# Perceiver layer: cross attention, latent self-attention, top-two mixture of eight experts

A Trainium2 kernel in raw Bass, and a series of changes to it. Each change is traced through the code, then its result is given.

The kernel keeps its activations in the SBUF buffer `X` as 16 tiles of eight batch entries and passes them through cross attention, self-attention in `attend`, and the expert layer in `mix_experts`. In the expert layer every compute engine runs its own `slots(t)` stream, and slot t also completes work of tile t - 1. The tensor engine runs `first` and `second` for eight experts, the scalar engine runs `gelu`, `half_tangent` and `scaled`, and the vector engine normalises, picks two experts and collects results. The Pool engine runs `spread`, `gather` and `finish`, and `keep` on the sync engine stores `Xo`. Ordering, within one engine as well as between engines, comes from semaphores, most of whose counts grow by a fixed amount per tile.

## The inputs

The reference program's inputs, by name, type and shape:

~~~text
x: float32 [128, 32, 128]
ctx_1024: float32 [128, 257, 128]
fside_SxS2_0: float32 [32, 257]
L0_attn_Wq: float32 [128, 128]
L0_attn_bq: float32 [128]
L0_attn_Wk: float32 [128, 128]
L0_attn_bk: float32 [128]
L0_attn_Wv: float32 [128, 128]
L0_attn_bv: float32 [128]
L0_attn_Wo: float32 [128, 128]
L0_attn_bo: float32 [128]
L0_ffn_gate_w: float32 [128, 8]
L0_ffn_w1: float32 [8, 128, 256]
L0_ffn_b1: float32 [8, 256]
L0_ffn_w2: float32 [8, 256, 128]
L0_ffn_b2: float32 [8, 128]
L0_ffn_ln_g: float32 [8, 128]
L0_ffn_ln_b: float32 [8, 128]
~~~

## The kernel

This version passes the check below. Parts that the changes do not touch are left out, as marked.

~~~python
from contextlib import ExitStack
import concourse.bass as bass
from concourse import mybir
F32 = mybir.dt.float32
I32 = mybir.dt.int32
U32 = mybir.dt.uint32
ALU = mybir.AluOpType
ACT = mybir.ActivationFunctionType
AX = mybir.AxisListType
B, L, D = 128, 32, 128
S = 257
H, DK = 16, 8
NE, F = 8, 256
EPS_LN, EPS_EXPERT = 1e-5, 1e-6
SCALE = float(DK) ** -0.5
P = 128
NQ, HQ = 4, 4
TB = 8
HB = TB // 2
T = B // TB
KT = 2
STEPS = 2 * TB
HSTEPS = STEPS // 2
DECAY = -0.25
MASKED = -1.0e30
def perceiver_layer(nc, x, ctx, fmask, Wq, bq, Wk, bk, Wv, bv, Wo, bo, gate_w, w1, b1, w2, b2, ln_g, ln_b, out, stages=3):
    with ExitStack() as es:
        def sb(name, shape, dt=F32):
            return es.enter_context(nc.sbuf_tensor(name, shape, dt))
        def sem(name):
            return es.enter_context(nc.semaphore(name))
# ... lines 32 to 40 left out
        X = sb("X", [P, T, 2 * D])
# ... lines 42 to 46 left out
        with ExitStack() as s0:
            fm = s0.enter_context(nc.sbuf_tensor("fm", [L, S], F32))
            ps0 = s0.enter_context(nc.psum_tensor("ps0", [P, 512], F32))
            block = s0.enter_context(nc.Block())
            @block.sync
            def _(sp):
                sp.dma_start(fm[:, :], fmask).then_inc(setup_in, 16)
# ... lines 54 to 79 left out
            def _(dve):
# ... lines 81 to 84 left out
                dve.tensor_scalar(own_scaled[:, :, :, :], own_of[:, :, :].unsqueeze(3).to_broadcast([P, 2, HQ, L]), SCALE, None,
                                  ALU.mult).then_inc(dve_set, 1)
                dve.tensor_tensor(hh_of[:, :], own_of[:, 0, :], own_of[:, 1, :], ALU.add).then_inc(dve_set, 1)
                dve.wait_ge(dve_set, 3)
                dve.tensor_scalar(hh_scaled[:, :, :], hh_of[:, :].unsqueeze(2).to_broadcast([P, HQ, L]), SCALE, None,
                                  ALU.mult).then_inc(dve_set, 1)
                dve.wait_ge(pe_set, 1)
                for u in range(2):
# ... lines 93 to 97 left out
        with ExitStack() as s1:
            def sb1(name, shape, dt=F32):
                return s1.enter_context(nc.sbuf_tensor(name, shape, dt))
            def ps1(name, shape):
                return s1.enter_context(nc.psum_tensor(name, shape, F32))
            def sem1(name):
                return s1.enter_context(nc.semaphore(name))
            V = sb1("V", [P, TB, KT, D])
# ... lines 106 to 119 left out
            E = sb1("E", [P, 2, HB * NQ, S])
# ... lines 121 to 127 left out
            SC = [ps1(f"SC{i}", [P, 2, 512]) for i in range(2)]
            ETP = [ps1(f"ETP{i}", [P, 512]) for i in range(2)]
            AV = ps1("AV", [P, HB, HQ * L])
            MISC = ps1("MISC", [P, 512])
            KTP = MISC[:, 0:S]
            TURN = MISC[:, 0:P]
# ... lines 134 to 151 left out
                def load_ctx(t, k):
                    sp.dma_start(V[:, 2 * k:2 * k + 2, :, :].rearrange("p b k c -> p b (k c)"),
                                 ctx[bass.ds(TB * t + 2 * k, 2), 0:KT * P, :].rearrange("b (p k) c -> p b (k c)", p=P)
                                 ).then_inc(ctx_in[k], 16)
                def load_last(t, h):
                    b0 = TB * t + HB * h
                    sp.dma_start(last_row[0:1, h, :, :], ctx[bass.ds(b0, HB), S - 1, :].unsqueeze(0)).then_inc(last_in[h], 16)
                    for j in range(HB):
                        sp.dma_start(last_rep[NQ * j:NQ * j + NQ, h, :],
                                     ctx[bass.ds(b0 + j, 1), S - 1, :].to_broadcast([NQ, D])).then_inc(last_in[h], 16)
                def load_x(t, h):
                    sp.dma_start(xh[:, h, :], x[bass.ds(TB * t + HB * h, HB), :, :].rearrange("b l c -> (b l) c")).then_inc(x_in[h], 16)
# ... lines 164 to 193 left out
            def _(pool):
# ... lines 195 to 197 left out
                def half(t, h, first=False):
# ... lines 199 to 204 left out
                    for u in range(2):
                        i = pool.tensor_tensor(
                            Qbd[:, h, u, :, :].rearrange("p j (q l) -> p j q l", q=HQ),
                            Qt[:, :].rearrange("p (j l) -> p j l", j=HB).unsqueeze(2).to_broadcast([P, HB, HQ, L]),
                            own_scaled[:, u, :, :].unsqueeze(1).to_broadcast([P, HB, HQ, L]), ALU.mult)
                    i.then_inc(q_bd, 1)
                    pool.wait_ge(last_in[h], 16 * (HB + 1) * (t + 1))
                    if not first:
                        pool.wait_ge(av_full, m - 1)
                    for j in range(HB):
                        i = pool.tensor_tensor(last_bd[:, h, j, :], last_rep[:, h, :], last_sel[:, j, :], ALU.mult)
                    i.then_inc(last_bd_set, 1)
                for h in range(2):
# ... lines 218 to 221 left out
            def run_tiles(steps, eng):
                steps(0, True, False)
                with eng.Fori(1, T - 1) as t:
                    steps(t, False, False)
                steps(T - 1, False, True)
            @block.tensor
            def _(pe):
                def turn_keys(t, j, first=False):
# ... lines 230 to 232 left out
                    if not first:
                        pe.wait_ge(kt_sb, b)
                        if j % HB == 2 and not (isinstance(t, int) and t == 0 and j == 2):
                            pe.wait_ge(lastt_sb, 2 * t + j // HB)
                    if j % HB == 0:
# ... lines 238 to 241 left out
                def turn_queries(t, h, first=False):
                    m = 2 * t + h
                    pe.wait_ge(xn_sb, m + 1)
                    if not first:
                        pe.wait_ge(kt_sb, HB * m)
                    pe.transpose(TURN, xn[:, :], ident[:, :]).then_inc(qt_ps, 1)
# ... lines 248 to 282 left out
                def turn_last(t, h, final=False):
                    m = 2 * t + h
                    if not final:
                        pe.wait_ge(kt_sb, HB * m + HB + 2)
                    pe.transpose(TURN[0:HB * NQ, :], E[:, h, :, S - 1], ident[:, :]).then_inc(lastt_ps, 1)
# ... lines 288 to 295 left out
                def turn_out(t, h):
                    pe.wait_ge(o_c, 2 * t + h + 1)
                    for j in range(HB):
                        i = pe.transpose(AV[:, j, :], O_c[:, j, :], ident[:, :])
                    i.then_inc(o_ps, 1)
                def back(t, s, lag):
                    return (t, s - lag) if s >= lag else (t - 1, s + STEPS - lag)
                def lagging(t, s):
                    fresh = isinstance(t, int) and t == 0
                    if not (fresh and s < 2):
                        tt, ss = back(t, s, 2)
# ... lines 307 to 344 left out
            def _(act):
                def keep_keys(t, j, first=False):
                    b = TB * t + j
                    act.wait_ge(kt_ps, b + 1)
                    if not first:
                        act.wait_ge(sc_ps, 2 * (b - 3))
                    act.activation(Kt[:, j % 4, :], KTP, ACT.Copy).then_inc(kt_sb, 1)
                def keep_queries(t, h, first=False):
                    m = 2 * t + h
                    act.wait_ge(qt_ps, m + 1)
                    if not first:
                        act.wait_ge(q_bd, m)
                    act.activation(Qt[:, :], TURN, ACT.Copy).then_inc(qt_sb, 1)
# ... lines 358 to 368 left out
                def keep_sums(t, h):
                    act.wait_ge(av_full, 2 * t + h + 1)
                    act.activation(O_c[:, :, :], AV[:, :, :], ACT.Copy).then_inc(o_c, 1)
                def steps(t, fresh, final):
                    for s in range(STEPS):
# ... lines 374 to 379 left out
                        if s % HSTEPS == 5 and not (final and s >= HSTEPS):
                            keep_queries(t if s < HSTEPS else t + 1, 1 if s < HSTEPS else 0)
                        if s % HSTEPS == 3 and not (fresh and s < HSTEPS):
                            keep_sums(t if s >= HSTEPS else t - 1, 0 if s >= HSTEPS else 1)
                keep_queries(0, 0, first=True)
                keep_keys(0, 0, first=True)
# ... lines 386 to 388 left out
            def _(dve):
# ... lines 390 to 400 left out
                def normalise2(t, h, first=False):
                    m = 2 * t + h
                    dve.wait_ge(rs, m + 1)
                    if not first:
                        dve.wait_ge(qt_ps, m)
                    dve.tensor_scalar(xn[:, :], xh[:, h, :], xmv[:, 0:1], xrs[:, 0:1], ALU.subtract, ALU.mult).then_inc(xn_sb, 1)
                def maxima(t, s, first=False):
                    n = STEPS * t + s
# ... lines 409 to 412 left out
                def keep_probs(t, s, first=False):
# ... lines 414 to 417 left out
                    dve.tensor_tensor(Et[:, s % 4, :, :, :].rearrange("p u k c -> p (u k c)"), ETP[s % 2][:, :],
                                      mask_T[:, :, :, :].rearrange("p u k c -> p (u k c)"), ALU.mult).then_inc(et_sb, 1)
                def keep_last(t, h):
                    m = 2 * t + h
                    dve.wait_ge(lastt_ps, m + 1)
                    if not (isinstance(t, int) and t == 0 and h == 0):
                        dve.wait_ge(av_full, m)
                    dve.tensor_tensor(last_Et[:, :], TURN[0:HB * NQ, :], mask_last[:, :], ALU.mult).then_inc(lastt_sb, 1)
                def invert(t, h):
                    m = 2 * t + h
                    dve.reciprocal(rden[:, :], den[:, h, :]).then_inc(rden_set, 1)
                def own_outputs(t, h):
                    m = 2 * t + h
                    dve.wait_ge(o_ps, m + 1)
                    dve.wait_ge(rden_set, m + 1)
                    if not (isinstance(t, int) and t == 0):
                        if h == 0:
                            dve.wait_ge(o_t, t)
                    for q in range(HQ):
                        r = slice(32 * q, 32 * q + 32)
                        i = dve.tensor_tensor(
                            O_n[r, :, HB * NQ * h:HB * NQ * (h + 1)].rearrange("p d u -> p u d"),
                            AV[r, :, :].rearrange("p j (g c) -> p (j g) c", g=NQ)[:, :, DK * q:DK * q + DK],
                            rden[r, :].unsqueeze(2).to_broadcast([32, HB * NQ, DK]), ALU.mult)
                    i.then_inc(o_n, 1)
                def add_tile(t):
                    dve.wait_ge(o_n, 2 * t + 2)
                    dve.transpose(O_t[:, :, :].rearrange("p d l -> p (d l)"), O_n[:, :, :].rearrange("p d u -> p (d u)")).then_inc(o_t, 1)
                    dve.wait_ge(o_t, t + 1)
                    xt = X[:, t, :] if isinstance(t, int) else X[:, bass.ds(t, 1), :].rearrange("p a c -> p (a c)")
                    dve.tensor_tensor(xt.rearrange("p (l d) -> p l d", d=DK), O_t[:, :, :].rearrange("p d l -> p l d"),
                                      xt.rearrange("p (l d) -> p l d", d=DK), ALU.add).then_inc(x1, 1)
                def back(t, s, lag):
                    return (t, s - lag) if s >= lag else (t - 1, s + STEPS - lag)
                def steps(t, fresh, final):
                    for s in range(STEPS):
# ... lines 454 to 457 left out
                        if not (fresh and s < HSTEPS):
# ... lines 459 to 466 left out
                            if s == 5:
                                add_tile(tt)
                        q = (t, 1) if s < HSTEPS else (t + 1, 0)
                        if not (final and s >= HSTEPS):
                            if s % HSTEPS == 2:
# ... lines 472 to 493 left out
def attend(nc, es, X, ident, hh_of, hh_scaled, Wq, bq, Wk, bk, Wv, bv, Wo, bo):
    with ExitStack() as s2:
        def sb(name, shape, dt=F32):
            return s2.enter_context(nc.sbuf_tensor(name, shape, dt))
        def ps(name, shape):
            return s2.enter_context(nc.psum_tensor(name, shape, F32))
        def sem(name):
            return s2.enter_context(nc.semaphore(name))
        W = {n: sb(f"W{n}", [P, D]) for n in "qkvo"}
# ... lines 503 to 526 left out
        E = sb("E2", [P, 2, HB * NQ, L])
# ... lines 528 to 533 left out
        PA = ps("PA", [P, 512])
        PV = [ps(f"PV{h}", [P, HB, D]) for h in range(2)]
        PS = [ps(f"PS{h}", [P, 512]) for h in range(2)]
        PE_ = [ps(f"PE{h}", [P, HB, HQ * L]) for h in range(2)]
        PY = ps("PY", [P, 2 * D])
# ... lines 539 to 541 left out
            def _(sp):
                for n, src in zip("qkvo", (Wq, Wk, Wv, Wo)):
                    sp.dma_start(W[n][:, :], src).then_inc(w_in, 16)
                for i, src in enumerate((bq, bk, bv)):
                    sp.dma_start(brow[i:i + 1, :], src.unsqueeze(0)).then_inc(w_in, 16)
                sp.dma_start(bo_row[:, :], bo.unsqueeze(0)).then_inc(w_in, 16)
# ... lines 548 to 576 left out
            def _(act):
                act.wait_ge(set_dve, 2)
                act.activation(lag_ln[:, :], lag[:, :], ACT.Ln).then_inc(set_act, 1)
                act.wait_ge(set_act, 1)
                act.activation(lag_ln[:, :], lag_ln[:, :], ACT.Copy, scale=DECAY).then_inc(set_act, 1)
# ... lines 582 to 599 left out
        def tile_of(t):
            return X[:, t, :] if isinstance(t, int) else X[:, bass.ds(t, 1), :].rearrange("p a c -> p (a c)")
        def run(body, eng):
            body(0, True)
            with eng.Fori(1, T - 1) as t:
                body(t, True)
            body(T - 1, False)
        def later(t):
            return not (isinstance(t, int) and t == 0)
        with nc.Block() as block:
            @block.vector
            def _(dve):
# ... lines 612 to 623 left out
                def norm(t):
                    dve.wait_ge(n_rs, t + 1)
                    if later(t):
                        dve.wait_ge(xt_ps, t)
                    xt = tile_of(t)
                    for e in range(2):
                        i = dve.tensor_scalar(xn[:, e, :], xt[:, e * D:(e + 1) * D], mv[:, e, 0:1], rs[:, e:e + 1],
                                              ALU.subtract, ALU.mult)
                    i.then_inc(n_xn, 1)
                def softmax_front(t, h):
# ... lines 634 to 650 left out
                def own(t, h):
# ... lines 652 to 655 left out
                    dve.tensor_tensor(Oc[:, :, HB * h:HB * h + HB, :].rearrange("p a b g -> p b a g"),
                                      PE_[h][:, :, :].rearrange("p j (a g) -> p j a g", g=NQ),
                                      hh_wide[:, :, :].rearrange("p q a -> p (q a)").unsqueeze(1).unsqueeze(3).to_broadcast(
                                          [P, HB, HQ * TB, NQ]), ALU.mult).then_inc(o_sb, 1)
                def add(t):
                    dve.wait_ge(y_ps, t + 1)
                    dve.wait_ge(xb, t + 1)
                    dve.tensor_tensor(tile_of(t), PY[:, :], Xb[:, :], ALU.add).then_inc(x2, 1)
# ... lines 664 to 685 left out
            def _(pool):
                def front(t):
# ... lines 688 to 690 left out
                    pool.tensor_tensor(Qbd[:, :, :, :], Qt[:, :, :].unsqueeze(2).to_broadcast([P, TB, HQ, L]),
                                       hh_scaled[:, :, :].unsqueeze(1).to_broadcast([P, TB, HQ, L]), ALU.mult).then_inc(q_bd, 1)
                def normalise(t, h):
                    m = 2 * t + h
# ... lines 695 to 697 left out
                    pool.tensor_tensor(En[:, h, :, :], E[:, h, :, :], sm[:, h, :].unsqueeze(2).to_broadcast([P, HB * NQ, L]),
                                       ALU.mult).then_inc(en_sb, 1)
                def power(t):
                    pool.wait_ge(n_var, t + 1)
                    if later(t):
                        pool.wait_ge(n_xn, t)
                    pool.tensor_tensor(rs[:, :], var[:, :], neg_half[:, :], ALU.pow).then_inc(n_rs, 1)
# ... lines 705 to 729 left out
                def turned(t):
                    act.wait_ge(xt_ps, t + 1)
                    if later(t):
                        act.wait_ge(v_ps[1], t)
                    for e in range(2):
                        i = act.activation(xT[:, :, 16 * e:16 * e + 16].rearrange("p b (q g) -> p q b g", q=HQ),
                                           PA[:, e * P:(e + 1) * P].rearrange("p (q b g) -> p q b g", q=HQ, b=TB), ACT.Copy)
                    i.then_inc(xt_sb, 1)
                def repeated(t):
                    act.wait_ge(xt_sb, t + 1)
                    act.activation(xT4[:, :, :, :], xT[:, :, :].unsqueeze(2).to_broadcast([P, TB, NQ, L]), ACT.Copy).then_inc(xt4_sb, 1)
# ... lines 741 to 762 left out
                def exponentials(t, h):
                    act.wait_ge(d_sb, 2 * t + h + 1)
                    flat = E[:, h, :, :].rearrange("p u s -> p (u s)")
                    act.activation(flat, flat, ACT.Exp).then_inc(e_sb, 1)
# ... lines 767 to 800 left out
                def project(t):
                    pe.wait_ge(xt_sb, t + 1)
                    rhs = xT[:, :, :].rearrange("p b l -> p (b l)")
                    pe.matmul(PA[:, 0:256], W["q"][:, :], rhs, start=True, stop=True)
                    pe.matmul(PA[:, 256:512], W["k"][:, :], rhs, start=True, stop=True).then_inc(qk_ps, 1)
# ... lines 806 to 834 left out
                def weigh(t, h):
                    m = 2 * t + h
                    pe.wait_ge(et_sb, m + 1)
                    pe.wait_ge(v_bd[h], t + 1)
                    for j in range(HB):
                        i = pe.matmul(PE_[h][:, j, :], Vbd[:, HB * h + j, :], Et[:, h, j, :], start=True, stop=True)
                    i.then_inc(o_ps, 1)
# ... lines 842 to 869 left out
def mix_experts(nc, es, X, ident, gate_w, w1, b1, w2, b2, ln_g, ln_b, out):
    with ExitStack() as s3:
        def sb(name, shape, dt=F32):
            return s3.enter_context(nc.sbuf_tensor(name, shape, dt))
        def ps(name, shape):
            return s3.enter_context(nc.psum_tensor(name, shape, F32))
        def sem(name):
            return s3.enter_context(nc.semaphore(name))
        FH = F // P
        NP = NE // 2
        G = sb("G3", [P, NE])
# ... lines 881 to 896 left out
        XB = sb("XB", [P, NE, 2, D])
# ... lines 898 to 904 left out
        hot = sb("hot", [P, 2, 2, NE])
        wt = sb("wt", [P, 2, NE])
        w_kept = sb("w_kept", [P, 2, NE // 2])
        wT = sb("wT", [NE, 2 * P])
        hid = sb("hid", [P, 2, FH, 2 * P])
        Z = sb("Z", [P, NP, 4, D])
# ... lines 911 to 917 left out
        Y = sb("Y", [P, 2, 4, D])
        U = sb("U", [P, 2, 4, D])
# ... lines 920 to 922 left out
        PH = [ps(f"PH{i}", [P, FH, 2 * P]) for i in range(2)]
        PO = [ps(f"PO{i}", [P, 4, D]) for i in range(2)]
        PA = ps("PA3", [P, 512])
        PW = ps("PW3", [P, 512])
        PB = ps("PB3", [P, 2 * D])
        w_in, set_pool, set_pe, set_dve = sem("w_in3"), sem("set_pool3"), sem("set_pe3"), sem("set_dve3")
        n_stat, n_mv, n_var, n_rs, n_xn = sem("n_stat3"), sem("n_mv3"), sem("n_var3"), sem("n_rs3"), sem("n_xn3")
        xt_ps, xt_sb, xb_sb = sem("xt_ps3"), sem("xt_sb3"), sem("xb_sb3")
        g_ps, g_sb, t_max, t_idx, t_gap, t_th, t_pr, t_hot, w_sb = (sem(n) for n in (
            "g_ps", "g_sb", "t_max", "t_idx", "t_gap", "t_th", "t_pr", "t_hot", "w_sb"))
        wt_ps, wt_sb, b_ps = sem("wt_ps3"), sem("wt_sb3"), sem("b_ps3")
        h_ps, h_sb, o_ps = sem("h_ps3"), sem("h_sb3"), sem("o_ps3")
        z_sb, z_st, z_m, z_v, z_r, z_s, z_b, y_sb, u_sb, acc_sb = (sem(n) for n in (
            "z_sb", "z_st", "z_m", "z_v", "z_r", "z_s", "z_b", "y_sb3", "u_sb3", "acc_sb"))
        x_b, r1, x3 = sem("x_b"), sem("r1"), sem("x3")
        stored = sem("stored")
        def tile_of(t):
            return X[:, t, :] if isinstance(t, int) else X[:, bass.ds(t, 1), :].rearrange("p a c -> p (a c)")
        def later(t):
            return not (isinstance(t, int) and t == 0)
        def run(slots, eng):
            slots(0)
            slots(1)
            with eng.Fori(2, T - 1) as t:
                slots(t)
            slots(T - 1)
# ... lines 949 to 961 left out
            def keep(t):
                sp.wait_ge(x3, t + 1)
                for q in range(HQ):
                    sp.dma_start(out[bass.ds(TB * t, TB), :, :].rearrange("b (g q e) c -> q b g (e c)", g=NQ, q=HQ)[q],
                                 Xo[32 * q:32 * q + 32, :]).then_inc(stored, 16)
# ... lines 967 to 971 left out
        def _(pool):
# ... lines 973 to 976 left out
            def power(t):
                pool.wait_ge(n_var, t + 1)
                if later(t):
                    pool.wait_ge(n_xn, t)
                pool.tensor_tensor(rs[:, :], var[:, :], neg_half[:, 0:2], ALU.pow).then_inc(n_rs, 1)
            def spread(t, p):
                pool.wait_ge(n_xn, t + 1)
                if later(t):
                    pool.wait_ge(z_sb, NP * (t - 1) + p + 1)
                pool.tensor_tensor(XB[:, 2 * p:2 * p + 2, :, :], xn[:, :, :].unsqueeze(1).to_broadcast([P, 2, 2, D]),
                                   b2r[:, 2 * p:2 * p + 2, :].unsqueeze(2).to_broadcast([P, 2, 2, D]), ALU.add).then_inc(xb_sb, 1)
            def inverse(t, q):
                pool.wait_ge(z_v, 2 * t + q + 1)
                pool.tensor_tensor(zr[:, q, :], zv[:, q, :], neg_half[:, :], ALU.pow).then_inc(z_r, 1)
            def gather(t, p):
                pool.wait_ge(u_sb, NP * t + p + 1)
                if p == 1:
                    pool.tensor_tensor(acc[:, :, :], U[:, 0, :, :], U[:, 1, :, :], ALU.add).then_inc(acc_sb, 1)
                else:
                    pool.wait_ge(acc_sb, (NP - 1) * t + p - 1)
                    pool.tensor_tensor(acc[:, :, :], acc[:, :, :], U[:, p % 2, :, :], ALU.add).then_inc(acc_sb, 1)
            def finish(t):
                pool.wait_ge(acc_sb, (NP - 1) * t + NP - 1)
                pool.tensor_tensor(res[:, :, :], acc[:, 0:2, :], acc[:, 2:4, :], ALU.add).then_inc(r1, 1)
                pool.wait_ge(x_b, t + 1)
                pool.wait_ge(r1, t + 1)
                if later(t):
                    pool.wait_ge(stored, 16 * HQ * t)
                pool.tensor_tensor(Xo[:, :], res[:, :, :].rearrange("p e d -> p (e d)"), tile_of(t), ALU.add).then_inc(x3, 1)
            def slots(t):
                last = isinstance(t, int) and t == T - 1
                if later(t):
                    inverse(t - 1, 1)
                    spread(t, 2)
                    if not (isinstance(t, int) and t == 1):
                        finish(t - 2)
                    spread(t, 3)
                    gather(t - 1, 1)
                if not last:
                    power(t + 1)
                inverse(t, 0)
                if later(t):
                    gather(t - 1, 2)
                if not last:
                    spread(t + 1, 0)
                if later(t):
                    gather(t - 1, 3)
                if not last:
                    spread(t + 1, 1)
            power(0)
            for p in range(NP):
                spread(0, p)
            run(slots, pool)
            inverse(T - 1, 1)
            finish(T - 2)
            for p in range(1, NP):
                gather(T - 1, p)
            finish(T - 1)
        @block.tensor
        def _(pe):
            def turn(t):
                pe.wait_ge(n_xn, t + 1)
                if later(t):
                    pe.wait_ge(g_sb, t)
                for e in range(2):
                    i = pe.transpose(PA[:, e * P:(e + 1) * P], xn[:, e, :], ident[:, :])
                i.then_inc(xt_ps, 1)
            def gates(t):
                for e in range(2):
                    i = pe.matmul(PA[:, 256 + NE * e:256 + NE * e + NE], xT[:, e * P:(e + 1) * P], G[:, :], start=True, stop=True)
                i.then_inc(g_ps, 1)
            def turn_weights(t):
                pe.wait_ge(w_sb, t + 1)
                if later(t):
                    pe.wait_ge(wt_sb, t)
                for e in range(2):
                    i = pe.transpose(PW[0:NE, e * P:(e + 1) * P], wt[:, e, :], ident[:, :])
                i.then_inc(wt_ps, 1)
            def mix_bias(t):
                pe.wait_ge(wt_sb, t + 1)
                if later(t):
                    pe.wait_ge(x_b, t)
                for e in range(2):
                    i = pe.matmul(PB[:, e * D:(e + 1) * D], wT[:, e * P:(e + 1) * P], b_rows[:, :], start=True, stop=True)
                i.then_inc(b_ps, 1)
            def first(t, x):
                n = NE * t + x
                if x == 0:
                    pe.wait_ge(xt_sb, t + 1)
                if not (isinstance(t, int) and t == 0 and x < 2):
                    pe.wait_ge(h_sb, n - 1)
                for a in range(FH):
                    i = pe.matmul(PH[x % 2][:, a, :], W1[:, x, a * P:(a + 1) * P], xT[:, :], start=True, stop=True)
                i.then_inc(h_ps, 1)
            def second(t, x):
                n = NE * t + x
                pe.wait_ge(h_sb, n + 1)
                p = x // 2
                if x % 2 == 0 and not (isinstance(t, int) and t == 0 and p < 2):
                    pe.wait_ge(z_sb, NP * t + p - 1)
                for e in range(2):
                    for a in range(FH):
                        i = pe.matmul(PO[p % 2][:, 2 * (x % 2) + e, :], hid[:, x % 2, a, e * P:(e + 1) * P], W2[:, x, a, :],
                                      start=(a == 0), stop=(a == FH - 1))
                i.then_inc(o_ps, 1)
            def slots(t):
                last = isinstance(t, int) and t == T - 1
                for x in range(NE):
                    first(t, x)
                    if x == 0:
                        gates(t)
                    if x == NE - 1 and not last:
                        turn(t + 1)
                    if x > 0:
                        second(t, x - 1)
                    elif later(t):
                        second(t - 1, NE - 1)
                    if x == 4:
                        turn_weights(t)
                    if x == 5:
                        mix_bias(t)
            pe.wait_ge(w_in, 16 * 8)
            pe.transpose(PW[:, 0:NE * FH], b1_rows[:, :], ident[0:NE * FH, 0:NE * FH]).then_inc(set_pe, 1)
            pe.wait_ge(set_dve, 1)
            turn(0)
            run(slots, pe)
            second(T - 1, NE - 1)
        @block.scalar
        def _(act):
            def turned(t):
                act.wait_ge(xt_ps, t + 1)
                if later(t):
                    act.wait_ge(h_ps, NE * t)
                    act.wait_ge(g_ps, t)
                act.activation(xT[:, :], PA[:, 0:256], ACT.Copy).then_inc(xt_sb, 1)
            def gelu(t, x):
                n = NE * t + x
                act.wait_ge(h_ps, n + 1)
                if not (isinstance(t, int) and t == 0 and x < 2):
                    act.wait_ge(o_ps, n - 1)
                for a in range(FH):
                    i = act.activation(hid[:, x % 2, a, :], PH[x % 2][:, a, :], ACT.Gelu, bias=b1c[:, FH * x + a:FH * x + a + 1])
                i.then_inc(h_sb, 1)
            def half_tangent(t):
                act.wait_ge(t_gap, t + 1)
                if later(t):
                    act.wait_ge(t_pr, t)
                act.activation(th[:, :], gap[:, :], ACT.Tanh, scale=0.5).then_inc(t_th, 1)
            def weights(t):
                act.wait_ge(wt_ps, t + 1)
                if later(t):
                    act.wait_ge(b_ps, t)
                act.activation(wT[:, :], PW[0:NE, 0:2 * P], ACT.Copy).then_inc(wt_sb, 1)
            def scaled(t, p, x):
                n = NP * t + p
                if x == 0:
                    act.wait_ge(z_b, 2 * t + p // 2 + 1)
                    if not (isinstance(t, int) and t == 0 and p < 2):
                        act.wait_ge(u_sb, n - 1)
                for k in range(2 * x, 2 * x + 2):
                    f = 4 * (p % 2) + k
                    i = act.activation(Y[:, p % 2, k, :], Z[:, p, k, :], ACT.Identity, scale=zs[:, p // 2, f:f + 1],
                                       bias=zb[:, p // 2, f:f + 1])
                if x == 1:
                    i.then_inc(y_sb, 1)
            def slots(t):
                last = isinstance(t, int) and t == T - 1
                for x in range(NE):
                    gelu(t, x)
                    if x == NE - 1 and not last:
                        turned(t + 1)
                    if x == 4:
                        weights(t)
                    if x == NE - 1:
                        scaled(t, 0, 0)
                    elif later(t):
                        scaled(t - 1, (x + 1) // 2, (x + 1) % 2)
                    if x == 1:
                        half_tangent(t)
            act.wait_ge(set_dve, 1)
            turned(0)
            run(slots, act)
            for x in range(NE - 1):
                scaled(T - 1, (x + 1) // 2, (x + 1) % 2)
        @block.vector
        def _(dve):
            def norm_stats(t):
                xt = tile_of(t)
                for e in range(2):
                    i = dve.bn_stats(stat[:, e, :], xt[:, e * D:(e + 1) * D])
                i.then_inc(n_stat, 1)
            def norm_mean(t):
                dve.wait_ge(n_stat, t + 1)
                dve.nop(nofuse=True)
                for e in range(2):
                    i = dve.bn_aggr(mv[:, e, :], stat[:, e, :])
                i.then_inc(n_mv, 1)
            def norm_var(t):
                dve.wait_ge(n_mv, t + 1)
                dve.tensor_scalar(var[:, :], mv[:, :, 1], EPS_LN, None, ALU.add).then_inc(n_var, 1)
            def norm(t):
                dve.wait_ge(n_rs, t + 1)
                if later(t):
                    dve.wait_ge(xt_ps, t)
                    dve.wait_ge(xb_sb, NP * t)
                xt = tile_of(t)
                for e in range(2):
                    i = dve.tensor_scalar(xn[:, e, :], xt[:, e * D:(e + 1) * D], mv[:, e, 0:1], rs[:, e:e + 1],
                                          ALU.subtract, ALU.mult)
                i.then_inc(n_xn, 1)
            def keep_gates(t):
                dve.wait_ge(g_ps, t + 1)
                dve.tensor_copy(gs[:, :, :], PA[:, 256:256 + 2 * NE].rearrange("p (e x) -> p e x", e=2)).then_inc(g_sb, 1)
            def choose(t):
                dve.wait_ge(g_sb, t + 1)
                dve.nop(nofuse=True)
                for e in range(2):
                    i = dve.max(top[:, e, :], gs[:, e, :])
                i.then_inc(t_max, 1)
            def places(t):
                dve.wait_ge(t_max, t + 1)
                dve.tensor_tensor(gap[:, :], top[:, :, 0], top[:, :, 1], ALU.subtract).then_inc(t_gap, 1)
                for e in range(2):
                    i = dve.max_index(top_i[:, e, :], top[:, e, :], gs[:, e, :])
                i.then_inc(t_idx, 1)
            def one_hot(t):
                dve.wait_ge(t_idx, 3 * t + 1)
                dve.tensor_copy(top_f[:, :, :], top_i[:, :, 0:2]).then_inc(t_idx, 1)
            def one_hot2(t):
                dve.wait_ge(t_idx, 3 * t + 2)
                dve.tensor_tensor(hot[:, :, :, :], iota_f[:, :].unsqueeze(1).unsqueeze(1).to_broadcast([P, 2, 2, NE]),
                                  top_f[:, :, :].unsqueeze(3).to_broadcast([P, 2, 2, NE]), ALU.is_equal).then_inc(t_idx, 1)
            def shares(t):
                dve.wait_ge(t_th, t + 1)
                dve.tensor_scalar(pr[:, :, 0], th[:, :], 0.5, 0.5, ALU.mult, ALU.add)
                dve.tensor_scalar(pr[:, :, 1], th[:, :], -0.5, 0.5, ALU.mult, ALU.add).then_inc(t_pr, 1)
            def weigh(t):
                if later(t):
                    dve.wait_ge(wt_ps, t)
                    dve.tensor_copy(w_kept[:, :, :], wt[:, :, NE // 2:NE])
                dve.wait_ge(t_pr, t + 1)
                dve.wait_ge(t_idx, 3 * t + 3)
                dve.tensor_tensor(hot[:, :, :, :], hot[:, :, :, :], pr[:, :, :].unsqueeze(3).to_broadcast([P, 2, 2, NE]),
                                  ALU.mult).then_inc(t_hot, 1)
            def weigh2(t):
                dve.wait_ge(t_hot, t + 1)
                dve.tensor_tensor(wt[:, :, :], hot[:, :, 0, :], hot[:, :, 1, :], ALU.add).then_inc(w_sb, 1)
            def collect(t, p):
                n = NP * t + p
                dve.wait_ge(o_ps, NE * t + 2 * p + 2)
                dve.wait_ge(xb_sb, n + 1)
                if later(t):
                    dve.wait_ge(y_sb, NP * (t - 1) + p + 1)
                dve.tensor_tensor(Z[:, p, :, :], PO[p % 2][:, :, :], XB[:, 2 * p:2 * p + 2, :, :].rearrange("p x e d -> p (x e) d"),
                                  ALU.add).then_inc(z_sb, 1)
            def stats(t, p):
                n = NP * t + p
                dve.wait_ge(z_sb, n + 1)
                for i4 in range(4):
                    i = dve.bn_stats(zstat[:, p, i4, :], Z[:, p, i4, :])
                i.then_inc(z_st, 1)
            def spans(q):
                return [zstat[:, 2 * q:2 * q + 2, :, j] for j in (1, 2, 4, 5)]
            def wide(a, q):
                return a[:, q, :].rearrange("p (a b) -> p a b", a=2)
            def variance(t, q):
                m = 2 * t + q
                me, ve, mo, vo = spans(q)
                dve.wait_ge(z_st, NP * t + 2 * q + 2)
                dve.tensor_tensor(wide(zd, q), me, mo, ALU.subtract)
                dve.tensor_tensor(wide(zv, q), ve, vo, ALU.add)
                dve.tensor_tensor(wide(zm, q), me, mo, ALU.add).then_inc(z_m, 1)
                dve.wait_ge(z_m, 2 * m + 1)
                dve.tensor_tensor(zd[:, q, :], zd[:, q, :], zd[:, q, :], ALU.mult)
                dve.tensor_scalar(zv[:, q, :], zv[:, q, :], 1.0 / D, EPS_EXPERT, ALU.mult, ALU.add).then_inc(z_m, 1)
            def variance2(t, q):
                m = 2 * t + q
                dve.wait_ge(z_m, 2 * m + 2)
                dve.scalar_tensor_tensor(zv[:, q, :], zd[:, q, :], 0.25, zv[:, q, :], ALU.mult, ALU.add).then_inc(z_v, 1)
            def factors(t, q):
                m = 2 * t + q
                dve.wait_ge(z_r, m + 1)
                dve.wait_ge(w_sb, t + 1 + q)
                if later(t):
                    dve.wait_ge(y_sb, NP * (t - 1) + 2 * q + 2)
                dve.tensor_tensor(zs[:, q, :].rearrange("p (x e) -> p e x", x=4), zr[:, q, :].rearrange("p (x e) -> p e x", x=4),
                                  (wt[:, :, 0:NE // 2] if q == 0 else w_kept[:, :, :]), ALU.mult).then_inc(z_s, 1)
            def factors2(t, q):
                m = 2 * t + q
                dve.wait_ge(z_s, m + 1)
                dve.scalar_tensor_tensor(zb[:, q, :], zm[:, q, :], -0.5, zs[:, q, :], ALU.mult, ALU.mult).then_inc(z_b, 1)
            def gained(t, p):
                n = NP * t + p
                k = p % 2
                dve.wait_ge(y_sb, n + 1)
                if p >= 2:
                    dve.wait_ge(acc_sb, (NP - 1) * t + p - 1)
                elif later(t):
                    dve.wait_ge(acc_sb, (NP - 1) * (t - 1) + 2 + p)
                dve.tensor_tensor(U[:, k, :, :].rearrange("p (x e) d -> p x e d", x=2),
                                  Y[:, k, :, :].rearrange("p (x e) d -> p x e d", x=2),
                                  gr[:, 2 * p:2 * p + 2, :].unsqueeze(2).to_broadcast([P, 2, 2, D]), ALU.mult).then_inc(u_sb, 1)
            def biased(t):
                dve.wait_ge(b_ps, t + 1)
                dve.tensor_tensor(tile_of(t), tile_of(t), PB[:, :], ALU.add).then_inc(x_b, 1)
            def slots(t):
                last = isinstance(t, int) and t == T - 1
                keep_gates(t)
                if later(t):
                    collect(t - 1, 3)
                choose(t)
                if later(t):
                    stats(t - 1, 3)
                places(t)
                if later(t):
                    variance(t - 1, 1)
                if later(t):
                    variance2(t - 1, 1)
                    gained(t - 1, 0)
                one_hot(t)
                collect(t, 0)
                one_hot2(t)
                stats(t, 0)
                shares(t)
                weigh(t)
                if not last:
                    norm_stats(t + 1)
                weigh2(t)
                if later(t):
                    factors(t - 1, 1)
                if not last:
                    norm_mean(t + 1)
                if later(t):
                    factors2(t - 1, 1)
                    gained(t - 1, 1)
                if not last:
                    norm_var(t + 1)
                collect(t, 1)
                stats(t, 1)
                if later(t):
                    gained(t - 1, 2)
                variance(t, 0)
                variance2(t, 0)
                if not last:
                    norm(t + 1)
                collect(t, 2)
                biased(t)
                stats(t, 2)
                factors(t, 0)
                if later(t):
                    gained(t - 1, 3)
                factors2(t, 0)
            dve.wait_ge(set_pool, 2)
            dve.tensor_copy(iota_f[:, :], iota_i[:, :])
            dve.wait_ge(set_pe, 1)
            dve.tensor_copy(b1c[:, :], PW[:, 0:NE * FH]).then_inc(set_dve, 1)
            norm_stats(0)
            norm_mean(0)
            norm_var(0)
            norm(0)
            run(slots, dve)
            collect(T - 1, 3)
            stats(T - 1, 3)
            gained(T - 1, 0)
            variance(T - 1, 1)
            variance2(T - 1, 1)
            gained(T - 1, 1)
            dve.wait_ge(w_sb, T)
            dve.tensor_copy(w_kept[:, :, :], wt[:, :, NE // 2:NE]).then_inc(w_sb, 1)
            factors(T - 1, 1)
            factors2(T - 1, 1)
            gained(T - 1, 2)
            gained(T - 1, 3)
def store(nc, es, X, out):
    done = es.enter_context(nc.semaphore("stored_dbg"))
    block = es.enter_context(nc.Block())
    @block.sync
    def _(sp):
        for q in range(HQ):
            for b in range(TB):
                sp.dma_start(out.rearrange("(t b) (g q e) c -> q b g t (e c)", t=T, g=NQ, q=HQ)[q, b],
                             X[32 * q + NQ * b:32 * q + NQ * b + NQ, :, :]).then_inc(done, 16)
        sp.wait_ge(done, 16 * HQ * TB)
_INS = ["x", "ctx_1024", "fside_SxS2_0"] + ["L0_attn_" + n for n in ("Wq", "bq", "Wk", "bk", "Wv", "bv", "Wo", "bo")] + [
    "L0_ffn_" + n for n in ("gate_w", "w1", "b1", "w2", "b2", "ln_g", "ln_b")]
def kernel(**inputs):
    import numpy as _np
    import concourse.bacc as _bacc
    from concourse import mybir as _mybir
# ... lines 1366 to 1368 left out
    for name in _INS:
        a = _np.ascontiguousarray(inputs[name])
        arrays[f"in_{name}_dram"] = a
        args.append(nc.dram_tensor(f"in_{name}_dram", a.shape, _mybir.dt.from_np(a.dtype), kind="ExternalInput").ap())
    args.append(nc.dram_tensor("out_0_dram", (B, L, D), F32, kind="ExternalOutput").ap())
# ... lines 1374 to 1377 left out
~~~

## The check

Each version is built for the chip and then run in the instruction-level simulator with its race detector on. The run must end, and the outputs must be finite and agree with the reference within bounds. A version can fail by a data race (a PSUM bank conflict among them), a semaphore race, a deadlock, NaN or inf, wrong values, a read of memory that it has not written, or a refusal by the build. The simulator fills memory that was never written with NaN and refuses most reads of bytes that still belong to an earlier tile.

## Change 1, to the kernel above

~~~diff
--- before.py
+++ after.py
@@ -1028,7 +1028,6 @@
                 spread(0, p)
             run(slots, pool)
             inverse(T - 1, 1)
-            finish(T - 2)
             for p in range(1, NP):
                 gather(T - 1, p)
             finish(T - 1)
@@ -1091,9 +1090,9 @@
                         second(t, x - 1)
                     elif later(t):
                         second(t - 1, NE - 1)
+                    if x == 3:
+                        turn_weights(t)
                     if x == 4:
-                        turn_weights(t)
-                    if x == 5:
                         mix_bias(t)
             pe.wait_ge(w_in, 16 * 8)
             pe.transpose(PW[:, 0:NE * FH], b1_rows[:, :], ident[0:NE * FH, 0:NE * FH]).then_inc(set_pe, 1)
@@ -1145,7 +1144,9 @@
                     gelu(t, x)
                     if x == NE - 1 and not last:
                         turned(t + 1)
-                    if x == 4:
+                    if x == 1:
+                        half_tangent(t)
+                    if x == 3:
                         weights(t)
                     if x == NE - 1:
                         scaled(t, 0, 0)
@@ -1211,15 +1212,15 @@
                 dve.tensor_scalar(pr[:, :, 0], th[:, :], 0.5, 0.5, ALU.mult, ALU.add)
                 dve.tensor_scalar(pr[:, :, 1], th[:, :], -0.5, 0.5, ALU.mult, ALU.add).then_inc(t_pr, 1)
             def weigh(t):
-                if later(t):
-                    dve.wait_ge(wt_ps, t)
-                    dve.tensor_copy(w_kept[:, :, :], wt[:, :, NE // 2:NE])
                 dve.wait_ge(t_pr, t + 1)
                 dve.wait_ge(t_idx, 3 * t + 3)
                 dve.tensor_tensor(hot[:, :, :, :], hot[:, :, :, :], pr[:, :, :].unsqueeze(3).to_broadcast([P, 2, 2, NE]),
                                   ALU.mult).then_inc(t_hot, 1)
             def weigh2(t):
                 dve.wait_ge(t_hot, t + 1)
+                if later(t):
+                    dve.wait_ge(wt_ps, t)
+                dve.tensor_copy(w_kept[:, :, :], wt[:, :, NE // 2:NE])
                 dve.tensor_tensor(wt[:, :, :], hot[:, :, 0, :], hot[:, :, 1, :], ALU.add).then_inc(w_sb, 1)
             def collect(t, p):
                 n = NP * t + p
@@ -1260,7 +1261,7 @@
                 if later(t):
                     dve.wait_ge(y_sb, NP * (t - 1) + 2 * q + 2)
                 dve.tensor_tensor(zs[:, q, :].rearrange("p (x e) -> p e x", x=4), zr[:, q, :].rearrange("p (x e) -> p e x", x=4),
-                                  (wt[:, :, 0:NE // 2] if q == 0 else w_kept[:, :, :]), ALU.mult).then_inc(z_s, 1)
+                                  wt[:, :, 4 * q:4 * q + 4], ALU.mult).then_inc(z_s, 1)
             def factors2(t, q):
                 m = 2 * t + q
                 dve.wait_ge(z_s, m + 1)
@@ -1317,10 +1318,10 @@
                     gained(t - 1, 2)
                 variance(t, 0)
                 variance2(t, 0)
+                collect(t, 2)
+                biased(t)
                 if not last:
                     norm(t + 1)
-                collect(t, 2)
-                biased(t)
                 stats(t, 2)
                 factors(t, 0)
                 if later(t):
~~~

The change removes the tail's `finish(T - 2)`, adds a `half_tangent` call, runs `turn_weights`, `mix_bias` and `weights` earlier, moves the `w_kept` copy into `weigh2`, lets `factors` read `wt` directly, and puts `norm` after `biased`. Two things are to be checked: whether `x3` reaches every count that `keep` waits for, and whether `wt` still holds tile `t - 1` when `factors(t - 1, 1)` reads it.

The slots call `finish(t - 2)` for t = 2 to 15, tiles 0 to 13, and the tail now calls only `finish(T - 1)`. That call waits for `stored` at 16 * 4 * 15 = 960. `keep(14)` supplies the last 64 and waits for `x3` at 15, which stands at 14: a circle in the tail. `weigh2(t)` stands before `factors(t - 1, 1)`, so from slot 1 that call reads tile t's weights. `weigh2(0)` also copies `wt` before anything wrote it.

Another place is met earlier. At `x == 1` the scalar engine calls `half_tangent(t)` twice, since the old call after `scaled` remains. In slot 0 both wait only for `t_gap` at 1, and `scaled` is skipped. Both write all of `th`, with no wait on `t_th` between; the Trainium skill's ScalarE page says back-to-back ACTIVATEs overlap. The two writes are a data race.

The bytes are equal, so this pair of writes alone would not harm a chip. `weigh2(0)` comes later, because it stands behind `t_th`, `t_pr` and `t_hot`.

Verdict: it fails with a data race.

Result: the version failed with a data race.

~~~text
RaceCondition: Single-core race (core 0)
WRITE(th) without proper synchronization with prior op WRITE(th) which is Activation instruction #1032, but this WRITE is only synchronized with Activation instructions through #1027.
Prior Instruction I-3615 : ACT Activation wait:S[t_gap]>=1 out=[dt.float32@th_set:[[2, 128], [1, 2]]] in=[dt.float32@gap_set:[[2, 128], [1, 2]], 0, 0.5, 0] func=ActivationFunctionType.Tanh  update:S[t_th]++1
Current Instruction I-3617 : ACT Activation wait:S[t_gap]>=1 out=[dt.float32@th_set:[[2, 128], [1, 2]]] in=[dt.float32@gap_set:[[2, 128], [1, 2]], 0, 0.5, 0] func=ActivationFunctionType.Tanh  update:S[t_th]++1
~~~

## Change 2, to the kernel above

~~~diff
--- before.py
+++ after.py
@@ -1006,11 +1006,8 @@
             def slots(t):
                 last = isinstance(t, int) and t == T - 1
                 if later(t):
+                    spread(t, 3)
                     inverse(t - 1, 1)
-                    spread(t, 2)
-                    if not (isinstance(t, int) and t == 1):
-                        finish(t - 2)
-                    spread(t, 3)
                     gather(t - 1, 1)
                 if not last:
                     power(t + 1)
@@ -1019,16 +1016,17 @@
                     gather(t - 1, 2)
                 if not last:
                     spread(t + 1, 0)
+                    spread(t + 1, 1)
                 if later(t):
                     gather(t - 1, 3)
+                    finish(t - 1)
                 if not last:
-                    spread(t + 1, 1)
+                    spread(t + 1, 2)
             power(0)
             for p in range(NP):
                 spread(0, p)
             run(slots, pool)
             inverse(T - 1, 1)
-            finish(T - 2)
             for p in range(1, NP):
                 gather(T - 1, p)
             finish(T - 1)
@@ -1091,9 +1089,9 @@
                         second(t, x - 1)
                     elif later(t):
                         second(t - 1, NE - 1)
+                    if x == 3:
+                        turn_weights(t)
                     if x == 4:
-                        turn_weights(t)
-                    if x == 5:
                         mix_bias(t)
             pe.wait_ge(w_in, 16 * 8)
             pe.transpose(PW[:, 0:NE * FH], b1_rows[:, :], ident[0:NE * FH, 0:NE * FH]).then_inc(set_pe, 1)
@@ -1145,14 +1143,14 @@
                     gelu(t, x)
                     if x == NE - 1 and not last:
                         turned(t + 1)
-                    if x == 4:
+                    if x == 1:
+                        half_tangent(t)
+                    if x == 3:
                         weights(t)
                     if x == NE - 1:
                         scaled(t, 0, 0)
                     elif later(t):
                         scaled(t - 1, (x + 1) // 2, (x + 1) % 2)
-                    if x == 1:
-                        half_tangent(t)
             act.wait_ge(set_dve, 1)
             turned(0)
             run(slots, act)
@@ -1211,15 +1209,15 @@
                 dve.tensor_scalar(pr[:, :, 0], th[:, :], 0.5, 0.5, ALU.mult, ALU.add)
                 dve.tensor_scalar(pr[:, :, 1], th[:, :], -0.5, 0.5, ALU.mult, ALU.add).then_inc(t_pr, 1)
             def weigh(t):
-                if later(t):
-                    dve.wait_ge(wt_ps, t)
-                    dve.tensor_copy(w_kept[:, :, :], wt[:, :, NE // 2:NE])
                 dve.wait_ge(t_pr, t + 1)
                 dve.wait_ge(t_idx, 3 * t + 3)
                 dve.tensor_tensor(hot[:, :, :, :], hot[:, :, :, :], pr[:, :, :].unsqueeze(3).to_broadcast([P, 2, 2, NE]),
                                   ALU.mult).then_inc(t_hot, 1)
             def weigh2(t):
                 dve.wait_ge(t_hot, t + 1)
+                if later(t):
+                    dve.wait_ge(wt_ps, t)
+                    dve.tensor_copy(w_kept[:, :, :], wt[:, :, NE // 2:NE])
                 dve.tensor_tensor(wt[:, :, :], hot[:, :, 0, :], hot[:, :, 1, :], ALU.add).then_inc(w_sb, 1)
             def collect(t, p):
                 n = NP * t + p
@@ -1260,7 +1258,7 @@
                 if later(t):
                     dve.wait_ge(y_sb, NP * (t - 1) + 2 * q + 2)
                 dve.tensor_tensor(zs[:, q, :].rearrange("p (x e) -> p e x", x=4), zr[:, q, :].rearrange("p (x e) -> p e x", x=4),
-                                  (wt[:, :, 0:NE // 2] if q == 0 else w_kept[:, :, :]), ALU.mult).then_inc(z_s, 1)
+                                  wt[:, :, 4 * q:4 * q + 4], ALU.mult).then_inc(z_s, 1)
             def factors2(t, q):
                 m = 2 * t + q
                 dve.wait_ge(z_s, m + 1)
@@ -1317,10 +1315,10 @@
                     gained(t - 1, 2)
                 variance(t, 0)
                 variance2(t, 0)
+                collect(t, 2)
+                biased(t)
                 if not last:
                     norm(t + 1)
-                collect(t, 2)
-                biased(t)
                 stats(t, 2)
                 factors(t, 0)
                 if later(t):
~~~

The change reorders the `spread` calls, runs `finish(t - 1)` inside slot `t`, moves several weight and norm steps, copies `w_kept` in `weigh2`, and lets `factors` read `wt` for both halves. Two things are to be checked: whether the new order of `spread`, `gather` and `finish` leaves no cycle of waits, and whether `wt` holds the weights of tile `t - 1` when `factors(t - 1, 1)` reads it.

`spread(t, 3)` waits for `z_sb` at 4t, raised by `collect(t - 1, 3)` early in the vector engine's slot t. `norm(t + 1)` needs `xb_sb` at 4t + 4, which that spread completes, and `spread(t + 1, 0)` follows it. `gained(t - 1, 3)` needs `acc_sb` at 3t - 1 from `gather(t - 1, 2)`, and `finish(t - 1)` needs 3t from the gather just ahead. No cycle arises there.

For `wt`, `weigh2(t)` waits for `t_hot` and `wt_ps`, then issues the copy into `w_kept`, which reads `wt[:, :, NE // 2:NE]`. The next instruction writes all of `wt`. The copy raises no semaphore and no wait stands between the two. The Trainium skill's VectorE page calls the drain between ops a start-to-start gap, not a data-visibility fence. From slot 1 on, the write of `wt` is unordered against the copy's read: a data race.

`factors(t - 1, 1)` stands after `weigh2(t)` and would read tile t's weights, a second fault. It is met later, because `weigh2(1)` precedes `factors(0, 1)`.

Verdict: it fails with a data race.

Result: the version failed with a data race.

~~~text
RaceCondition: Single-core race (core 0)
WRITE(wt) without proper synchronization with prior op READ(wt) which is DVE instruction #1287, but this WRITE is only synchronized with DVE instructions through #1284.
Prior Instruction I-4064 : DVE TensorCopy wait:S[wt_ps3]>=1 out=[dt.float32@w_kept_set:[[8, 128], [1, 8]]] in=[dt.float32@wt_set+4:[[16, 128], [8, 2], [1, 4]]] 
Current Instruction I-4065 : DVE TensorTensor out=[dt.float32@wt_set:[[16, 128], [1, 16]]] in=[dt.float32@hot_set:[[32, 128], [16, 2], [1, 8]], dt.float32@hot_set+8:[[32, 128], [16, 2], [1, 8]]] op=AluOpType.add  update:S[w_sb]++1
~~~

## Change 3, to the kernel above

This one passes the check and is taken as given; later changes start from it.

~~~diff
--- before.py
+++ after.py
@@ -1341,7 +1341,6 @@
             variance(T - 1, 1)
             variance2(T - 1, 1)
             gained(T - 1, 1)
-            dve.wait_ge(w_sb, T)
             dve.tensor_copy(w_kept[:, :, :], wt[:, :, NE // 2:NE]).then_inc(w_sb, 1)
             factors(T - 1, 1)
             factors2(T - 1, 1)
~~~

## Change 4, on top of change 3

~~~diff
--- before.py
+++ after.py
@@ -1006,11 +1006,8 @@
             def slots(t):
                 last = isinstance(t, int) and t == T - 1
                 if later(t):
+                    spread(t, 3)
                     inverse(t - 1, 1)
-                    spread(t, 2)
-                    if not (isinstance(t, int) and t == 1):
-                        finish(t - 2)
-                    spread(t, 3)
                     gather(t - 1, 1)
                 if not last:
                     power(t + 1)
@@ -1019,10 +1016,12 @@
                     gather(t - 1, 2)
                 if not last:
                     spread(t + 1, 0)
+                    spread(t + 1, 1)
                 if later(t):
                     gather(t - 1, 3)
+                    finish(t - 1)
                 if not last:
-                    spread(t + 1, 1)
+                    spread(t + 1, 2)
             power(0)
             for p in range(NP):
                 spread(0, p)
@@ -1145,7 +1144,9 @@
                     gelu(t, x)
                     if x == NE - 1 and not last:
                         turned(t + 1)
-                    if x == 4:
+                    if x == 1:
+                        half_tangent(t)
+                    if x == 3:
                         weights(t)
                     if x == NE - 1:
                         scaled(t, 0, 0)
@@ -1220,6 +1221,8 @@
                                   ALU.mult).then_inc(t_hot, 1)
             def weigh2(t):
                 dve.wait_ge(t_hot, t + 1)
+                if later(t):
+                    dve.wait_ge(wt_ps, t)
                 dve.tensor_tensor(wt[:, :, :], hot[:, :, 0, :], hot[:, :, 1, :], ALU.add).then_inc(w_sb, 1)
             def collect(t, p):
                 n = NP * t + p
@@ -1256,11 +1259,11 @@
             def factors(t, q):
                 m = 2 * t + q
                 dve.wait_ge(z_r, m + 1)
-                dve.wait_ge(w_sb, t + 1 + q)
+                dve.wait_ge(w_sb, t + 1)
                 if later(t):
                     dve.wait_ge(y_sb, NP * (t - 1) + 2 * q + 2)
                 dve.tensor_tensor(zs[:, q, :].rearrange("p (x e) -> p e x", x=4), zr[:, q, :].rearrange("p (x e) -> p e x", x=4),
-                                  (wt[:, :, 0:NE // 2] if q == 0 else w_kept[:, :, :]), ALU.mult).then_inc(z_s, 1)
+                                  wt[:, :, 4 * q:4 * q + 4], ALU.mult).then_inc(z_s, 1)
             def factors2(t, q):
                 m = 2 * t + q
                 dve.wait_ge(z_s, m + 1)
@@ -1316,11 +1319,11 @@
                 if later(t):
                     gained(t - 1, 2)
                 variance(t, 0)
+                biased(t)
                 variance2(t, 0)
+                collect(t, 2)
                 if not last:
                     norm(t + 1)
-                collect(t, 2)
-                biased(t)
                 stats(t, 2)
                 factors(t, 0)
                 if later(t):
@@ -1341,7 +1344,6 @@
             variance(T - 1, 1)
             variance2(T - 1, 1)
             gained(T - 1, 1)
-            dve.tensor_copy(w_kept[:, :, :], wt[:, :, NE // 2:NE]).then_inc(w_sb, 1)
             factors(T - 1, 1)
             factors2(T - 1, 1)
             gained(T - 1, 2)
~~~

The change reorders `spread`, calls `finish(t - 1)` inside slot `t`, adds a `half_tangent` call, moves `weights`, `biased` and `norm`, and has `factors` read `wt` instead of `w_kept`. Two things are to be checked: whether `finish` raises `x3` exactly once for each tile that `keep` stores from `Xo`, and whether `wt` still belongs to tile `t - 1` when `factors(t - 1, 1)` reads it.

The slots now call `finish(t - 1)` for t = 1 to 15, tiles 0 to 14, and the tail still calls `finish(T - 2)` and `finish(T - 1)`. Tile 14 is finished twice and `x3` reaches 17. The repeat brings it to 16, the count that `keep(15)` waits for, while `Xo` holds tile 14. `weigh2(t)` precedes `factors(t - 1, 1)`, which now waits for `w_sb` at t instead of t + 1 and then reads `wt` after tile t's write was issued. Both places are faults, in the tail and from slot 1.

Slot 0 already breaks at a third place. At `x == 1` the scalar engine calls `half_tangent(t)` ahead of `scaled`, and the call after `scaled` is still there. With t = 0 each call waits only for `t_gap` at 1, and `elif later(t)` skips `scaled`. Two Tanh activations then write the whole of `th`, and no scalar-engine wait on `t_th` orders the second behind the first. That is a data race. The values are equal, so the overlap alone is harmless on a chip.

Verdict: it fails with a data race.

Result: the version failed with a data race.

~~~text
RaceCondition: Single-core race (core 0)
WRITE(th) without proper synchronization with prior op WRITE(th) which is Activation instruction #1032, but this WRITE is only synchronized with Activation instructions through #1027.
Prior Instruction I-3624 : ACT Activation wait:S[t_gap]>=1 out=[dt.float32@th_set:[[2, 128], [1, 2]]] in=[dt.float32@gap_set:[[2, 128], [1, 2]], 0, 0.5, 0] func=ActivationFunctionType.Tanh  update:S[t_th]++1
Current Instruction I-3626 : ACT Activation wait:S[t_gap]>=1 out=[dt.float32@th_set:[[2, 128], [1, 2]]] in=[dt.float32@gap_set:[[2, 128], [1, 2]], 0, 0.5, 0] func=ActivationFunctionType.Tanh  update:S[t_th]++1
~~~
